# A change to a kernel

A Trainium2 kernel in raw Bass. Each change is traced through the code before it is run; then its result is given, and at the end why.

## The inputs

The reference program's inputs, by name, type and shape:

~~~text
L0_attn_x3d: float32 [16, 256, 128]
L0_attn_nu_log: float32 [32]
L0_attn_theta_log: float32 [32]
L0_attn_B_re: float32 [32, 128]
L0_attn_B_im: float32 [32, 128]
L0_attn_C_re: float32 [128, 32]
L0_attn_C_im: float32 [128, 32]
L0_attn_D_mat: float32 [128, 128]
L0_attn_W1: float32 [128, 512]
L0_attn_W2: float32 [512, 128]
L0_attn_res_logit: float32 []
L0_ffn_Wg: float32 [128, 8]
L0_ffn_W1: float32 [8, 128, 512]
L0_ffn_b1: float32 [8, 512]
L0_ffn_W2: float32 [8, 512, 128]
L0_ffn_b2: float32 [8, 128]
~~~

## The kernel

This version passes the check below. Parts that the changes do not touch are left out, as marked.

~~~python
from contextlib import ExitStack
import concourse.bass as bass
from concourse import mybir
P = 128
F32 = mybir.dt.float32
F32R = mybir.dt.float32r
U32 = mybir.dt.uint32
I32 = mybir.dt.int32
ALU = mybir.AluOpType
ACT = mybir.ActivationFunctionType
AX_X = mybir.AxisListType.X
D = 128
NS = 32
H = 512
HB = H // P
E = 8
CHUNK = 512
QT = CHUNK // P
ROW = D + 2
EPS = 1e-5
ROUND = 1.5 * 2.0**23
# ... lines 22 to 30 stand in the diff
        return
    eng.wait_ge(sem, value)
def build(nc, x, nu_log, theta_log, B_re, B_im, C_re, C_im, D_mat, W1, W2, res_logit,
          Wg, FW1, fb1, FW2, fb2, out):
    NSEQ, S, _ = x.shape
    T = NSEQ * S
    NCH = T // CHUNK
    NT = T // P
    assert sum(PARTS) == NCH
    tiles = [QT * n for n in PARTS]
# ... lines 41 to 43 left out
    MT = sum(slots)
# ... lines 45 to 47 left out
    x_t = x.rearrange("b s d -> (b s) d").rearrange("(c q p) d -> c p q d", q=QT, p=P)
    out_t = out.rearrange("b s d -> (b s) d").rearrange("(c q p) d -> c p q d", q=QT, p=P)
    ctx = ExitStack()
    with ctx:
        def sb(name, shape, dt=F32):
            return ctx.enter_context(nc.sbuf_tensor(name, shape, dt))
        def sem(name):
            return ctx.enter_context(nc.semaphore(name))
        slots_d = nc.dram_tensor("slots_d", [MT * SLOTS, ROW], F32, kind="Internal").ap()
        results_d = nc.dram_tensor("results_d", [2 * T + MT * SLOTS, D], F32, kind="Internal").ap()
        bank = [ctx.enter_context(nc.psum_tensor(f"bank{i}", [P, 512], F32)) for i in range(8)]
        XT_PS, BU_PS, Y_PS, Z_PS, R_PS, LG_PS = bank[0], bank[1], bank[2], bank[5], bank[6], bank[7]
        H_PS = [bank[3], bank[4]]
        XTB_PS, ZB_PS, YB_PS = bank[0], [bank[1], bank[2]], [bank[5], bank[6]]
        ident = sb("ident", [P, P])
        ones = sb("ones", [P, P])
        before = sb("before", [P, P])
        rev = sb("rev", [P, E])
        tok = sb("tok", [P, NT])
        dump = sb("dump", [P, MT * SQ])
        jio = sb("jio", [P, MMAX])
        restart = sb("restart", [P, E * NTP])
        zeros = sb("zeros", [P, 4 * ROW])
        base_e = sb("base_e", [P, 4])
        halves = sb("halves", [P, 4])
        minus = sb("minus", [P, 4])
# ... lines 74 to 81 stand in the diff
        gam = sb("gam", [P, 1])
        turn = sb("turn", [P, 4])
        late = sb("late", [P, 4 * CHUNK])
        early = sb("early", [P, 4 * P + 2 * NS + S + 2 * E])
        steps = early[:, 4 * P + 2 * NS:4 * P + 2 * NS + S]
        ph, ph2 = (late[:, n * CHUNK:(n + 1) * CHUNK].rearrange("p (a s) -> p a s", a=2) for n in range(2))
        cs = sb("cs", [P, 2, S])
        tin = sb("tin", [P, S])
        rdec = sb("rdec", [P, 2, S])
        sgl = sb("sgl", [P, 4])
        ball, dm = early[:, 0:P], early[:, P:2 * P]
        cc = early[:, 2 * P:4 * P].rearrange("p (a n) -> p a n", a=2)
        cre, cim = early[:, 4 * P:4 * P + NS], early[:, 4 * P + NS:4 * P + 2 * NS]
        bt_h, bt_l = sb("bt_h", [P, P], F32R), sb("bt_l", [P, P], F32R)
        dt_h, dt_l = sb("dt_h", [P, P], F32R), sb("dt_l", [P, P], F32R)
        wcs = sb("wcs", [P, 2, P])
        wuse = [sb(f"wuse{i}", [P, 4, H], F32R) for i in range(2)]
        w1_h, w1_l, w2_h, w2_l = (wuse[0][:, n, :] for n in range(4))
        wg = sb("wg", [P, E])
        wgc = sb("wgc", [P, E])
        fst = late[:, 2 * CHUNK:4 * CHUNK].rearrange("p (a h) -> p a h", a=2)
# ... lines 103 to 113 stand in the diff
        h32 = sb("h32", [P, 2, CHUNK])
        h_h, h_l = sb("h_h", [P, HB, CHUNK], F32R), sb("h_l", [P, HB, CHUNK], F32R)
        rt = sb("rt", [P, CHUNK])
        st6 = sb("st6", [P, QT, 6])
# ... lines 118 to 123 left out
        bst = rows[0:E, 0].rearrange("p t r -> p (t r)")[:, 0:H + D]
# ... lines 125 to 146 left out
        xbt_h = [xt_h[:, k, 0:SLOTS] for k in range(2)]
        xbt_l = [xt_l[:, k, 0:SLOTS] for k in range(2)]
        yt = rt
        wslot = sb("wslot", [P, MT * SQ])
        dest = sb("dest", [P, MT * SQ], U32)
        sent = rows[:, 1].rearrange("p t r -> p (t r)")
        y01 = sent[:, 0:4 * CHUNK].rearrange("p (k a q d) -> p k a q d", k=2, a=2, q=QT)
# ... lines 154 to 161 stand in the diff
            rt_ready row0_ready row1_ready lg_ready lg_sb
            hits_ready rank_ready rank_sb xin_ready xex_ready route_ready
            dispatched0 dispatched1 prefilled bias_loaded biasT_ready fbias_ready
            xTb_ready meta_ready wuse_ready xb_hi xb_lo preb_ready gelu_b hbh_ready hbh1_ready hbl_ready
            zb_ready yt_ready yT_ready yo_ready returned0 returned1
            f_sum f_r f_st f_mv f_ve f_rstd f_nmr f_res""".split()
        sm = {n: sem(n) for n in names}
        xr_loaded = [sem(f"xr_loaded{i}") for i in range(2)]
# ... lines 170 to 173 left out
        NFW = 2 * E
# ... lines 175 to 178 left out
        def fw_stage_in(n):
            return fst[:, n % 2, :] if n < E else fst[:, n % 2, :].rearrange("p (c d) -> p c d", c=HB)
        def fw_dst(n, part):
            place = 2 * (n // E) + part
            return fw[:, n % E, place * H:(place + 1) * H]
        def wait_loaded(eng, g, k):
            eng.wait_ge(xb_loaded[k], 8 * (g - k) + 16)
# ... lines 186 to 210 stand in the diff
                wait(sp, sm["fw_lo"], n - 1)
# ... lines 212 to 218 stand in the diff
                for n in range(2 * c + 2, min(2 * c + 4, NFW)):
                    weights(n)
            sp.wait_ge(sm["fw_lo"], NFW)
            for p in range(2):
                M, g0 = slots[p], slot0[p]
                sp.wait_ge(sm[f"dispatched{p}"], 16 * 2 * tiles[p])
                def load(g, k):
                    wait(sp, sm["xTb_ready"], g - 1)
                    wait(sp, sm["meta_ready"], g - 1)
                    sp.dma_start(xb[:, k], slots_d[bass.ds(g * SLOTS, SLOTS), :].rearrange("(q p) r -> p q r", p=P)).then_inc(xb_loaded[k], 16)
# ... lines 229 to 235 left out
            def results(c, k):
                for a in range(2):
                    src = results_d[bass.ds(c * CHUNK + a * T, CHUNK), :].rearrange("(q p) d -> p q d", p=P)
                    sp.dma_start(y01[:, k, a], src).then_inc(y01_loaded[k], 16)
            def store(c, k):
                sp.dma_start(out_t[c] if isinstance(c, int) else
                             out_t[bass.ds(c, 1)].rearrange("a p q d -> (a p) q d"), res[:, k]).then_inc(stored[k], 16)
            sp.wait_ge(sm["returned0"], 16 * SQ * slots[0])
            sp.wait_ge(sm["returned1"], 16 * SQ * slots[1])
            for k in range(2):
                results(k, k)
            with sp.Fori(0, NCH // 2 - 1) as i:
                for k in range(2):
                    sp.wait_ge(sm["f_res"], 2 * i + (k + 1))
                    store(2 * i + k, k)
                    results(2 * i + (k + 2), k)
            for k in range(2):
                sp.wait_ge(sm["f_res"], NCH - 1 + k)
# ... lines 254 to 295 stand in the diff
                pool.tensor_tensor(fw_dst(n, 1), fw_stage(n), fw_dst(n, 0).bitcast(F32), ALU.subtract).then_inc(sm["fw_lo"], 1)
            def norm(c):
                pool.wait_ge(sm["mv_ready"], QT * (c + 1))
                wait(pool, sm["row0_ready"], c)
                pool.tensor_tensor(var_e[:], mv[:, :, 1], epss[:, 0:4], ALU.add).then_inc(sm["ve_ready"], 1)
                pool.tensor_tensor(nmean[:], mv[:, :, 0], minus[:], ALU.mult)
                pool.wait_ge(sm["ve_ready"], c + 1)
                pool.tensor_tensor(rstd[:, QT * c:QT * (c + 1)], var_e[:], mhalves[:], ALU.pow).then_inc(sm["rstd_ready"], 1)
                pool.wait_ge(sm["rstd_ready"], c + 1)
                pool.tensor_tensor(nmr[:], nmean[:], rstd[:, QT * c:QT * (c + 1)], ALU.mult).then_inc(sm["nmr_ready"], 1)
            def dispatch(p, i):
                for k in range(2):
                    pool.indirect_dma_start(out=slots_d, out_offset=bass.IndirectOffsetOnAxis(ap=slot_i[:, k, i:i + 1], axis=0),
                                            in_=rows[:, k, i, :], in_offset=None).then_inc(sm[f"dispatched{p}"], 16)
            def send_back(p, j):
                g = slot0[p] + j
                pool.wait_ge(sm["yo_ready"], g + 1)
                for q in range(SQ):
                    pool.indirect_dma_start(out=results_d, out_offset=bass.IndirectOffsetOnAxis(ap=dest[:, SQ * g + q:SQ * g + q + 1], axis=0),
# ... lines 315 to 334 stand in the diff
                dispatch(1, i)
            for p in range(2):
                for j in range(slots[p]):
                    send_back(p, j)
            def final_norm(c):
                pool.wait_ge(sm["f_mv"], QT * (c + 1))
                wait(pool, sm["f_res"], c)
                pool.tensor_tensor(var_e[:], mv[:, :, 1], epss[:, 4:8], ALU.add).then_inc(sm["f_ve"], 1)
                pool.tensor_tensor(nmean[:], mv[:, :, 0], minus[:], ALU.mult)
                pool.wait_ge(sm["f_ve"], c + 1)
                pool.tensor_tensor(rstd[:, 0:QT], var_e[:], mhalves[:], ALU.pow).then_inc(sm["f_rstd"], 1)
                pool.wait_ge(sm["f_rstd"], c + 1)
                pool.tensor_tensor(nmr[:], nmean[:], rstd[:, 0:QT], ALU.mult).then_inc(sm["f_nmr"], 1)
            final_norm(0)
            with pool.Fori(1, NCH) as c:
# ... lines 350 to 368 stand in the diff
                    i = QT * c + q
                    last = act.activation(rows[:, 0, i, 0:D], R_PS[:, q * D:(q + 1) * D], ACT.Identity, bias=nmr[:, q:q + 1], scale=rstd[:, i:i + 1])
# ... lines 371 to 382 stand in the diff
                    wait(act, sm["hl_ready"], n - 1)
                    act.activation(h32[:, b % 2, :], H_PS[b % 2][:], ACT.Gelu_apprx_tanh).then_inc(sm["h_act"], 1)
# ... lines 385 to 405 stand in the diff
            rows_of(NCH - 1)
            softmax_exp(1)
            act.preload_act_table_set("gelu_and_others")
            def step(s, g, k, now, prev, nxt):
                if prev:
                    act.wait_ge(sm["zb_ready"], g)
                    wait(act, sm["yT_ready"], g - 1)
                    act.activation(yt[:, 0:SLOTS], ZB_PS[1 - k][:, 0:SLOTS], ACT.Identity,
                                   bias=buse[:, 1 - k, HB:HB + 1]).then_inc(sm["yt_ready"], 1)
                if now:
                    for b in range(HB):
                        act.wait_ge(sm["preb_ready"], HB * g + (b + 1))
                        wait(act, sm["hbl_ready"], HB * g + (b - 1))
                        act.activation(h32[:, b % 2, 0:SLOTS], H_PS[b % 2][:, 0:SLOTS], ACT.Gelu,
                                       bias=buse[:, k, b:b + 1]).then_inc(sm["gelu_b"], 1)
                        if b % 2 == 0:
                            act.wait_ge(sm["gelu_b"], HB * g + (b + 1))
                            wait(act, sm["zb_ready"], g)
                            act.copy(ht_h[b], h32[:, b % 2, 0:SLOTS]).then_inc(sm["hbh_ready"], 1)
                if nxt:
                    act.wait_ge(sm["xTb_ready"], g + 2)
                    wait(act, sm["preb_ready"], HB * g)
                    act.copy(xbt_h[1 - k], XTB_PS[:, 0:SLOTS]).then_inc(sm["xb_hi"], 1)
                if prev:
                    act.wait_ge(sm["yT_ready"], g)
                    act.wait_ge(sm["meta_ready"], g)
                    for q in range(SQ):
                        i = (g - 1) * SQ + q
                        w = wslot[:, i:i + 1] if isinstance(i, int) else wslot[:, bass.ds(i, 1)]
                        last = act.activation(row_of_yo(g - 1, q), YB_PS[1 - k][:, q * D:(q + 1) * D], ACT.Copy, scale=w)
# ... lines 436 to 451 left out
            def final_apply(c, k):
                act.wait_ge(sm["f_nmr"], c + 1)
                wait(act, stored[k], 8 * (c - k))
                for q in range(QT):
                    last = act.activation(res[:, k, q, :], r3[:, q, :], ACT.Identity, bias=nmr[:, q:q + 1], scale=rstd[:, q:q + 1])
                last.then_inc(sm["f_res"], 1)
# ... lines 458 to 463 left out
        def _(dve):
            chain = [0]
            def link(ins):
                chain[0] += 1
                ins.then_inc(sm["dve_link"], 1)
                dve.wait_ge(sm["dve_link"], chain[0])
            dve.wait_ge(sm["exps_ready"], 1)
            link(dve.tensor_scalar(turn[:, 0:1], exps[:, 0:1], 0.15915494309189535, None, ALU.mult))
            link(dve.tensor_scalar(turn[:, 1:2], turn[:, 0:1], ROUND, -ROUND, ALU.add, ALU.add))
# ... lines 473 to 494 stand in the diff
            dve.tensor_tensor(w1_l, aw_st[:, 0, :], w1_h.bitcast(F32), ALU.subtract)
            dve.tensor_tensor(w2_l, aw_st[:, 1, :], w2_h.bitcast(F32), ALU.subtract).then_inc(sm["w_ready"], 1)
            dve.wait_ge(sm["sig_exp"], 1)
# ... lines 498 to 516 stand in the diff
                return t.rearrange("p (a s) -> p a s", a=2)
# ... lines 518 to 526 stand in the diff
                dve.wait_ge(sm["p_ready"], c + 1)
                dve.tensor_tensor_scan(ut, rdec[:, :, :].rearrange("p a s -> p (a s)"), pt, 0.0, ALU.mult, ALU.add).then_inc(sm["u_ready"], 1)
            def turn_back(c, n):
                dve.wait_ge(sm["u_ready"], c + 1)
                wait(dve, sm["y_ready"], c)
                dve.tensor_tensor(two((qc, qs)[n]), two(ut), both(cs[:, n, :]), ALU.mult).then_inc(sm["q_ready"], 1)
            def hidden_low(c, b):
                dve.wait_ge(sm["hh_ready"], HB * c + b + 1)
                dve.tensor_tensor(h_l[:, b, :], h32[:, b % 2, :], h_h[:, b, :].bitcast(F32), ALU.subtract).then_inc(sm["hl_ready"], 1)
            def stats(c):
                dve.wait_ge(sm["rt_ready"], c + 1)
                for q in range(QT):
                    dve.bn_stats(st6[:, q, :], R_PS[:, q * D:(q + 1) * D]).then_inc(sm["st_ready"], 1)
            def aggregate(c):
                dve.wait_ge(sm["st_ready"], QT * (c + 1))
                wait(dve, sm["nmr_ready"], c)
                for q in range(QT):
                    dve.bn_aggr(mv[:, q, :], st6[:, q, :]).then_inc(sm["mv_ready"], 1)
# ... lines 545 to 572 stand in the diff
                dve.wait_ge(sm["lg_sb"], starts[p] + PARTS[p])
                dve.wait_ge(sm["rstd_ready"], starts[p] + PARTS[p])
                def over_e(t):
                    return t.rearrange("p (n a) -> p n a", a=1).to_broadcast([P, n, E])
                link(dve.tensor_tensor(lgp, lgp, over_e(rstd[:, t0:t0 + n]), ALU.mult))
                for k in range(2):
                    src = lgp if k == 0 else lg2[:, 0:n, :]
# ... lines 580 to 621 left out
                link(dve.tensor_tensor(cmp[:, 0:M, :], jio[:, 0:M].rearrange("p (m a) -> p m a", a=1).to_broadcast([P, M, E]),
                                       cnt[:, 3:4, :].to_broadcast([P, M, E]), ALU.is_ge))
                link(dve.tensor_reduce(ej[:, 0:M], cmp[:, 0:M, :], AX_X, ALU.add))
                link(dve.tensor_scalar(ej7[:, 0:M], ej[:, 0:M], float(E - 1), None, ALU.min))
                dve.tensor_copy(expert[:, g0:g0 + M], ej7[:, 0:M]).then_inc(sm["route_ready"], 1)
            x_split(0)
            turn_in(0)
# ... lines 629 to 639 stand in the diff
            route(1)
            def weights_of(g, k):
                at = expert[0:1, g:g + 1] if isinstance(g, int) else expert[0:1, bass.ds(g, 1)]
                e = dve.value_load(at, min_val=0, max_val=E - 1)
                wait(dve, sm["zb_ready"], g - 1)
                dve.tensor_copy(wuse[k][:, :, :].rearrange("p a h -> p (a h)"), fw[:, bass.ds(e, 1), :].rearrange("p a h -> p (a h)"))
                wait(dve, sm["yt_ready"], g - 1)
                dve.tensor_copy(buse[:, k, :], fbias[:, bass.ds(e, 1), :].rearrange("p a b -> p (a b)")).then_inc(sm["wuse_ready"], 1)
            def meta(g, k):
# ... lines 649 to 652 left out
                dve.tensor_copy(cut(wslot), xb[:, k, :, D + 1]).then_inc(sm["meta_ready"], 1)
            def x_low(g, k):
                dve.wait_ge(sm["xb_hi"], g + 1)
                dve.tensor_tensor(xbt_l[k], XTB_PS[:, 0:SLOTS], xbt_h[k].bitcast(F32), ALU.subtract).then_inc(sm["xb_lo"], 1)
# ... lines 657 to 677 left out
            def final(c, k):
                dve.wait_ge(y01_loaded[k], 16 * (c - k) + 32)
                wait(dve, sm["f_st"], QT * c)
                dve.tensor_tensor(r2[:, :, :], y01[:, k, 0], y01[:, k, 1], ALU.add).then_inc(sm["f_sum"], 1)
                dve.wait_ge(sm["f_sum"], c + 1)
                wait(dve, sm["f_res"], c)
                dve.tensor_tensor(r3[:, :, :], r2[:, :, :], rows[:, 0, bass.ds(QT * c, QT), 0:D], ALU.add).then_inc(sm["f_r"], 1)
# ... lines 685 to 693 left out
            with dve.Fori(1, NCH // 2) as i:
                for k in range(2):
                    final(2 * i + k, k)
        @block.tensor
# ... lines 698 to 714 stand in the diff
                return mm(out_, wl, xh, start=False, stop=stop)
            def x_transposed(c):
                pe.wait_ge(xr_loaded[c % 2], 16 * (c // 2 + 1))
                wait(pe, sm["xt_sb"], c)
                for q in range(QT):
                    last = pe.transpose(XT_PS[:, q * P:(q + 1) * P], xr[:, c % 2, q, :], ident[:])
                last.then_inc(sm["xT_ready"], 1)
            def inputs(c):
                pe.wait_ge(sm["x_lo"], c + 1)
                wait(pe, sm["p_ready"], c)
                products(BU_PS[:], bt_h[:], bt_l[:], xt_h[:, c % 2, :], xt_l[:, c % 2, :], True, True).then_inc(sm["bu_ready"], 1)
# ... lines 726 to 732 stand in the diff
                last.then_inc(sm["lg_ready"], 1)
            def r_transposed(c):
                wait(pe, sm["row0_ready"], c)
# ... lines 736 to 768 stand in the diff
            x_transposed(0)
# ... lines 770 to 783 stand in the diff
            ranks(1)
            def xt(g, k):
                wait_loaded(pe, g, k)
                wait(pe, sm["xb_lo"], g)
                for q in range(SQ):
                    last = pe.transpose(XTB_PS[:, q * P:(q + 1) * P], xb[:, k, q, 0:D], ident[:])
                last.then_inc(sm["xTb_ready"], 1)
            def step(s, g, k, now, prev, nxt):
                w1h, w1l, w2h, w2l = (wuse[k][:, n, :] for n in range(4))
                if now:
                    pe.wait_ge(sm["wuse_ready"], g + 1)
                    pe.wait_ge(sm["xb_lo"], g + 1)
                    for b in range(HB):
                        wait(pe, sm["gelu_b"], HB * g + (b - 1))
# ... lines 798 to 801 left out
                if prev:
                    pe.wait_ge(sm["yt_ready"], g)
                    wait(pe, sm["yo_ready"], g - 2)
                    for q in range(SQ):
                        last = pe.transpose(YB_PS[1 - k][:, q * D:(q + 1) * D], yt[:, q * P:(q + 1) * P], ident[:])
                    last.then_inc(sm["yT_ready"], 1)
                if now:
                    for b in range(HB):
                        pe.wait_ge(sm["hbl_ready"], HB * g + (b + 1))
                        last = products(ZB_PS[k][:, 0:SLOTS], w2h[:, b * D:(b + 1) * D], w2l[:, b * D:(b + 1) * D],
# ... lines 812 to 859 left out
~~~

## The check

Each version is built for the chip and then run in the instruction-level simulator with its race detector on. The run must end, and the outputs must be finite and agree with the reference within bounds. A version can fail by a data race, a semaphore race, a deadlock, NaN or inf, wrong values, a read of memory that it has not written, or a refusal by the build. The simulator fills memory that was never written with NaN and refuses most reads of bytes that still belong to an earlier tile.

## Change 1, to the kernel above

~~~diff
--- before.py
+++ after.py
@@ -22,9 +22,10 @@
 ROUND15 = 1.5 * 2.0**8
 TWO_PI = 6.283185
 BIG = 3.0e38
-PARTS = (3, 5)
+PARTS = (4, 4)
 SQ = 3
 SLOTS = SQ * P
+PADS = 3
 YO = 21
 def wait(eng, sem, value):
     if isinstance(value, int) and value <= 0:
@@ -74,8 +75,8 @@
         epss = sb("epss", [P, 8])
         scratch = sb("scratch", [P, 1])
         mhalves = sb("mhalves", [P, 4])
-        logs = sb("logs", [P, 2])
-        exps = sb("exps", [P, 2])
+        logs = sb("logs", [P, 4])
+        exps = sb("exps", [P, 4])
         negnu = sb("negnu", [P, 1])
         decay = sb("decay", [P, 1])
         om = sb("om", [P, 1])
@@ -103,11 +104,11 @@
         fw = sb("fw", [P, E, 4 * H], F32R)
         fbias = sb("fbias", [P, E, HB + 1])
         buse = sb("buse", [P, 2, HB + 1])
-        work = sb("work", [P, max(YO * SLOTS, 10 * CHUNK)])
+        work = sb("work", [P, max(YO * SLOTS, 11 * CHUNK)])
         pt, ut, qc, qs = (work[:, n * CHUNK:(n + 1) * CHUNK] for n in range(4))
         xr = work[:, 4 * CHUNK:6 * CHUNK].rearrange("p (k q d) -> p k q d", k=2, q=QT)
-        xt32 = work[:, 6 * CHUNK:8 * CHUNK].rearrange("p (k n) -> p k n", k=2)
-        aw_st = work[:, 8 * CHUNK:10 * CHUNK].rearrange("p (a h) -> p a h", a=2)
+        xt32 = work[:, 6 * CHUNK:9 * CHUNK].rearrange("p (k n) -> p k n", k=3)
+        aw_st = work[:, 9 * CHUNK:11 * CHUNK].rearrange("p (a h) -> p a h", a=2)
         yo = work[:, 0:YO * SLOTS].rearrange("p (m q d) -> p m q d", m=YO, q=SQ)
         xt_h, xt_l = sb("xt_h", [P, 2, CHUNK], F32R), sb("xt_l", [P, 2, CHUNK], F32R)
         y_h, y_l = sb("y_h", [P, CHUNK], F32R), sb("y_l", [P, CHUNK], F32R)
@@ -154,8 +155,8 @@
         res = sent[:, 4 * CHUNK:6 * CHUNK].rearrange("p (k q d) -> p k q d", k=2, q=QT)
         r2 = sent[:, 6 * CHUNK:7 * CHUNK].rearrange("p (q d) -> p q d", q=QT)
         r3 = zeros[:, 0:CHUNK].rearrange("p (q d) -> p q d", q=QT)
-        names = """zero_ready const_ready par_loaded aw_loaded
-            exps_ready negnu_ready decay_ready om_ready gam_ready dve_link pool_link sig_exp cs_ready
+        names = """zero_ready const_ready par_loaded b_loaded aw_loaded
+            exps_ready negnu_ready decay_ready om_ready gam_ready dve_link pool_link ones_ready sig_exp cs_ready
             tables_ready ball_ready cc_ready setup_t setup_sb w_ready wgm_ready wgc_ready fw_hi fw_lo
             xT_ready xt_sb x_hi x_lo bu_ready p_ready u_ready q_ready y_ready y_hi y_lo
             pre_a h_act hh_ready hl_ready z_ready r_ready st_ready mv_ready ve_ready rstd_ready nmr_ready
@@ -186,25 +187,22 @@
         block = ctx.enter_context(nc.Block())
         @block.sync
         def _(sp):
-            for c in range(2):
-                sp.dma_start(xr[:, c], x_t[c]).then_inc(xr_loaded[c], 16)
+            def over_states(src):
+                return bass.AP(tensor=src.tensor, offset=0, ap=[[0, 4], [1, NS], [1, 1]])
+            sp.dma_start(logs[:, 0:1], over_states(theta_log)).then_inc(sm["par_loaded"], 16)
+            sp.dma_start(logs[:, 1:2], over_states(nu_log)).then_inc(sm["par_loaded"], 16)
+            sp.dma_start(logs[:, 2:3], bass.AP(tensor=res_logit.tensor, offset=0, ap=[[0, P], [1, 1]])).then_inc(sm["par_loaded"], 16)
             for k in range(4):
-                rng = slice(k * NS, (k + 1) * NS)
-                sp.dma_start(logs[rng, 0:1], theta_log.rearrange("(n a) -> n a", a=1)).then_inc(sm["par_loaded"], 16)
-                sp.dma_start(logs[rng, 1:2], nu_log.rearrange("(n a) -> n a", a=1)).then_inc(sm["par_loaded"], 16)
-                sp.dma_start(ball[rng, :], B_re if k in (0, 3) else B_im).then_inc(sm["par_loaded"], 16)
-            sp.dma_start(cre[:], C_re).then_inc(sm["par_loaded"], 16)
-            sp.dma_start(cim[:], C_im).then_inc(sm["par_loaded"], 16)
-            sp.dma_start(dm[:], D_mat).then_inc(sm["par_loaded"], 16)
-            sp.dma_start(sgl[:, 0:1], bass.AP(tensor=res_logit.tensor, offset=0, ap=[[0, P], [1, 1]])).then_inc(sm["par_loaded"], 16)
-            sp.dma_start(wg[:], Wg).then_inc(sm["par_loaded"], 16)
+                sp.dma_start(ball[k * NS:(k + 1) * NS, :], B_re if k in (0, 3) else B_im).then_inc(sm["b_loaded"], 16)
+            sp.dma_start(xr[:, 0], x_t[0]).then_inc(xr_loaded[0], 16)
+            sp.dma_start(cre[:], C_re).then_inc(sm["b_loaded"], 16)
+            sp.dma_start(cim[:], C_im).then_inc(sm["b_loaded"], 16)
+            sp.dma_start(dm[:], D_mat).then_inc(sm["b_loaded"], 16)
+            sp.dma_start(xr[:, 1], x_t[1]).then_inc(xr_loaded[1], 16)
             sp.dma_start(aw_st[:, 0, :], W1).then_inc(sm["aw_loaded"], 16)
             sp.dma_start(aw_st[:, 1, :].rearrange("p (c d) -> p c d", c=HB),
                          W2.rearrange("(c p) d -> p c d", p=P)).then_inc(sm["aw_loaded"], 16)
-            sp.wait_ge(sm["zero_ready"], 1)
-            n = MT * SQ // 4
-            sp.dma_start(slots_d.rearrange("(p a b) r -> p a (b r)", p=P, b=4),
-                         zeros[:, :].rearrange("p (a n) -> p a n", a=1).to_broadcast([P, n, 4 * ROW])).then_inc(sm["prefilled"], 16)
+            sp.dma_start(wg[:], Wg).then_inc(sm["bias_loaded"], 16)
             sp.dma_start(bst[:, 0:H], fb1).then_inc(sm["bias_loaded"], 16)
             sp.dma_start(bst[:, H:H + D], fb2).then_inc(sm["bias_loaded"], 16)
             def weights(n):
@@ -212,7 +210,14 @@
                 sp.dma_start(fw_stage_in(n), fw_src(n)).then_inc(fst_loaded[n % 2], 16)
             for n in range(2):
                 weights(n)
+            n = MT * SQ // 4
+            sp.wait_ge(sm["zero_ready"], 1)
+            padding = slots_d.rearrange("(p a b) r -> p a (b r)", p=P, b=4)
             for c in range(NCH):
+                if c < PADS:
+                    sp.dma_start(padding[:, n * c // PADS:n * (c + 1) // PADS],
+                                 zeros[:, :].rearrange("p (a n) -> p a n", a=1).to_broadcast([P, n * (c + 1) // PADS - n * c // PADS, 4 * ROW])
+                                 ).then_inc(sm["prefilled"], 16)
                 if c + 2 < NCH:
                     sp.wait_ge(sm["xT_ready"], c + 1)
                     sp.dma_start(xr[:, c % 2], x_t[c + 2]).then_inc(xr_loaded[c % 2], 16)
@@ -254,42 +259,41 @@
                 store(NCH - 2 + k, k)
             for k in range(2):
                 sp.wait_ge(stored[k], 16 * (NCH // 2))
-            sp.wait_ge(sm["prefilled"], 16)
+            sp.wait_ge(sm["prefilled"], 16 * PADS)
         @block.gpsimd
         def _(pool):
+            pool.memset(ident[:], 0.0).then_inc(sm["pool_link"], 1)
+            pool.memset(base_e[:], 2.718281828459045)
+            pool.memset(minus[:], -1.0)
+            pool.memset(halves[:], 0.5)
+            pool.memset(mhalves[:], -0.5).then_inc(sm["pool_link"], 1)
+            pool.iota(steps[:], [[1, S]], base=0, channel_multiplier=0, allow_small_or_imprecise_dtypes=True).then_inc(sm["const_ready"], 1)
+            pool.wait_ge(sm["par_loaded"], 16 * 3)
+            pool.wait_ge(sm["pool_link"], 2)
+            pool.tensor_tensor(exps[:, 0:2], base_e[:, 0:2], logs[:, 0:2], ALU.pow).then_inc(sm["exps_ready"], 1)
+            pool.wait_ge(sm["exps_ready"], 1)
+            pool.tensor_tensor(negnu[:], exps[:, 1:2], minus[:, 0:1], ALU.mult).then_inc(sm["negnu_ready"], 1)
+            pool.wait_ge(sm["negnu_ready"], 1)
+            pool.tensor_tensor(decay[:], base_e[:, 0:1], negnu[:], ALU.pow).then_inc(sm["decay_ready"], 1)
+            pool.affine_select(out=ident[:], in_=ident[:], compare_op=ALU.not_equal, fill=1.0, base=0,
+                               pattern=[[-1, P]], channel_multiplier=1).then_inc(sm["const_ready"], 1)
+            pool.wait_ge(sm["om_ready"], 1)
+            pool.tensor_tensor(gam[:], om[:], halves[:, 0:1], ALU.pow).then_inc(sm["gam_ready"], 1)
+            pool.tensor_tensor(exps[:, 2:3], logs[:, 2:3], minus[:, 0:1], ALU.mult).then_inc(sm["pool_link"], 1)
+            pool.wait_ge(sm["pool_link"], 3)
+            pool.tensor_tensor(sgl[:, 1:2], base_e[:, 0:1], exps[:, 2:3], ALU.pow).then_inc(sm["sig_exp"], 1)
             pool.memset(zeros[:], 0.0).then_inc(sm["zero_ready"], 1)
-            pool.memset(ident[:], 0.0).then_inc(sm["pool_link"], 1)
             pool.memset(ones[:], 1.0).then_inc(sm["pool_link"], 1)
             pool.memset(restart[:], 1.0).then_inc(sm["pool_link"], 1)
-            pool.memset(base_e[:], 2.718281828459045)
-            pool.memset(halves[:], 0.5)
-            pool.memset(minus[:], -1.0)
             pool.memset(epss[:, 0:4], EPS / 4)
-            pool.memset(epss[:, 4:8], EPS)
-            pool.memset(mhalves[:], -0.5).then_inc(sm["pool_link"], 1)
-            pool.iota(steps[:], [[1, S]], base=0, channel_multiplier=0, allow_small_or_imprecise_dtypes=True).then_inc(sm["const_ready"], 1)
-            pool.wait_ge(sm["par_loaded"], 16 * 17)
-            pool.wait_ge(sm["pool_link"], 4)
-            pool.tensor_tensor(exps[:], base_e[:, 0:2], logs[:], ALU.pow).then_inc(sm["exps_ready"], 1)
-            pool.wait_ge(sm["exps_ready"], 1)
-            pool.tensor_scalar(negnu[:], exps[:, 1:2], -1.0, None, ALU.mult).then_inc(sm["negnu_ready"], 1)
-            pool.wait_ge(sm["negnu_ready"], 1)
-            pool.tensor_tensor(decay[:], base_e[:, 0:1], negnu[:], ALU.pow).then_inc(sm["decay_ready"], 1)
-            pool.wait_ge(sm["om_ready"], 1)
-            pool.tensor_tensor(gam[:], om[:], halves[:, 0:1], ALU.pow).then_inc(sm["gam_ready"], 1)
-            pool.affine_select(out=ident[:], in_=ident[:], compare_op=ALU.not_equal, fill=1.0, base=0,
-                               pattern=[[-1, P]], channel_multiplier=1).then_inc(sm["const_ready"], 1)
-            for a, b, src, sign in ((0, 0, cre, 1.0), (0, 1, cim, -1.0), (1, 0, cim, -1.0), (1, 1, cre, -1.0)):
-                dstv = cc[:, a, :].rearrange("p (r b n) -> p r b n", r=2, b=2)[:, :, b, :]
-                pool.tensor_scalar(dstv, src[:, :].rearrange("p (a n) -> p a n", a=1).to_broadcast([P, 2, NS]),
-                                   sign, None, ALU.mult).then_inc(sm["cc_ready"], 1)
+            pool.memset(epss[:, 4:8], EPS).then_inc(sm["ones_ready"], 1)
+            pool.wait_ge(sm["pool_link"], 5)
             pool.affine_select(out=before[:], in_=ones[:], compare_op=ALU.is_gt, fill=0.0, base=0,
                                pattern=[[1, P]], channel_multiplier=-1).then_inc(sm["const_ready"], 1)
             pool.iota(rev[:], [[-1, E]], base=E, channel_multiplier=0, allow_small_or_imprecise_dtypes=True)
             pool.iota(tok[:], [[P, NT]], base=0, channel_multiplier=1, allow_small_or_imprecise_dtypes=True)
             pool.iota(dump[:], [[P, MT * SQ]], base=2 * T, channel_multiplier=1, allow_small_or_imprecise_dtypes=True)
             pool.iota(jio[:], [[1, MMAX]], base=0, channel_multiplier=0, allow_small_or_imprecise_dtypes=True)
-            pool.wait_ge(sm["pool_link"], 3)
             pool.memset(restart[:, :].rearrange("p (e t) -> p e t", e=E)[:, :, 0:1], 0.0).then_inc(sm["const_ready"], 1)
             def weights(n):
                 pool.wait_ge(sm["fw_hi"], n + 1)
@@ -315,20 +319,20 @@
                                             in_=yo[:, g % YO, q, :], in_offset=None).then_inc(sm[f"returned{p}"], 16)
             routed = PARTS[0] + 1
             first = 0
-            for c in range(NCH + 1):
+            for c in range(NCH + 2):
                 for n in range(2 * c, min(2 * c + 2, NFW)):
                     weights(n)
                 if c > routed:
                     if c == routed + 1:
-                        pool.wait_ge(sm["prefilled"], 16)
+                        pool.wait_ge(sm["prefilled"], 16 * PADS)
                         pool.wait_ge(sm["route_ready"], 1)
                         pool.wait_ge(sm["row1_ready"], PARTS[0])
-                    last = tiles[0] * (c - routed) // (NCH - 1 - routed) if c < NCH else tiles[0]
+                    last = tiles[0] * (c - routed) // (NCH + 1 - routed)
                     for i in range(first, last):
                         dispatch(0, i)
                     first = last
-                if c:
-                    norm(c - 1)
+                if c >= 2:
+                    norm(c - 2)
             pool.wait_ge(sm["route_ready"], 2)
             pool.wait_ge(sm["row1_ready"], NCH)
             for i in range(tile0[1], NT):
@@ -350,19 +354,13 @@
                 final_norm(c)
         @block.scalar
         def _(act):
-            act.wait_ge(sm["par_loaded"], 16 * 17)
-            act.activation(sgl[:, 1:2], sgl[:, 0:1], ACT.Exp, scale=-1.0).then_inc(sm["sig_exp"], 1)
-            act.wait_ge(sm["tables_ready"], 1)
-            act.activation(cs[:, :, :].rearrange("p a s -> p (a s)"), ph[:, :, :].rearrange("p a s -> p (a s)"),
-                           ACT.Sin, scale=TWO_PI).then_inc(sm["cs_ready"], 1)
-            act.preload_act_table_set("gelu_apprx_tanh_and_others")
             def weights(n):
                 act.wait_ge(fst_loaded[n % 2], 16 * (n // 2 + 1))
                 act.copy(fw_dst(n, 0), fw_stage(n)).then_inc(sm["fw_hi"], 1)
             def x_copy(c):
                 act.wait_ge(sm["xT_ready"], c + 1)
-                wait(act, sm["r_ready"], c - 1)
-                act.copy(xt32[:, c % 2, :], XT_PS[:]).then_inc(sm["xt_sb"], 1)
+                wait(act, sm["r_ready"], c - 2)
+                act.copy(xt32[:, c % 3, :], XT_PS[:]).then_inc(sm["xt_sb"], 1)
             def rows_of(c):
                 act.wait_ge(sm["nmr_ready"], c + 1)
                 for q in range(QT):
@@ -371,12 +369,11 @@
                 last.then_inc(sm["row0_ready"], 1)
                 act.wait_ge(sm["row0_ready"], c + 1)
                 act.copy(rows[:, 1, QT * c:QT * (c + 1), 0:D], rows[:, 0, QT * c:QT * (c + 1), 0:D]).then_inc(sm["row1_ready"], 1)
-            def chunk(c):
+            def y_high(c):
                 act.wait_ge(sm["y_ready"], c + 1)
                 wait(act, sm["pre_a"], HB * c)
                 act.copy(y_h[:], Y_PS[:]).then_inc(sm["y_hi"], 1)
-                if c >= 2:
-                    rows_of(c - 2)
+            def chunk(c):
                 for b in range(HB):
                     n = HB * c + b
                     act.wait_ge(sm["pre_a"], n + 1)
@@ -385,21 +382,33 @@
                     act.wait_ge(sm["h_act"], n + 1)
                     wait(act, sm["z_ready"], c)
                     act.copy(h_h[:, b, :], h32[:, b % 2, :]).then_inc(sm["hh_ready"], 1)
-                if c + 2 < NCH:
-                    x_copy(c + 2)
+                    if b == 1 and c + 2 < NCH:
+                        x_copy(c + 2)
+                if c >= 2:
+                    rows_of(c - 2)
+                if c + 1 < NCH:
+                    y_high(c + 1)
+                for n in range(2 * c, min(2 * c + 2, NFW)):
+                    weights(n)
             def softmax_exp(p):
                 act.wait_ge(sm["xin_ready"], p + 1)
                 n = tiles[p] * (E + 1)
                 act.activation(xex[:, 0:n], xin[:, 0:n], ACT.Exp).then_inc(sm["xex_ready"], 1)
+            act.wait_ge(sm["b_loaded"], 16 * 7)
+            for a, b, src, sign in ((0, 0, cre, 1.0), (0, 1, cim, -1.0), (1, 0, cim, -1.0), (1, 1, cre, -1.0)):
+                places = cc[:, a, :].rearrange("p (r b n) -> p r b n", r=2, b=2)[:, :, b, :]
+                act.activation(places, src[:, :].rearrange("p (a n) -> p a n", a=1).to_broadcast([P, 2, NS]),
+                               ACT.Copy, scale=sign).then_inc(sm["cc_ready"], 1)
+            act.wait_ge(sm["tables_ready"], 1)
+            act.activation(cs[:, :, :].rearrange("p a s -> p (a s)"), ph[:, :, :].rearrange("p a s -> p (a s)"),
+                           ACT.Sin, scale=TWO_PI).then_inc(sm["cs_ready"], 1)
+            act.preload_act_table_set("gelu_apprx_tanh_and_others")
             x_copy(0)
             x_copy(1)
-            for n in range(2):
-                weights(n)
+            y_high(0)
             for c in range(NCH):
                 chunk(c)
-                for n in range(2 * c + 2, min(2 * c + 4, NFW)):
-                    weights(n)
-                if c == PARTS[0]:
+                if c == PARTS[0] + 1:
                     softmax_exp(0)
                     act.preload_act_table_set("gelu_apprx_tanh_and_others")
             rows_of(NCH - 2)
@@ -473,22 +482,25 @@
             link(dve.tensor_tensor(turn[:, 0:1], turn[:, 0:1], turn[:, 1:2], ALU.subtract))
             link(dve.tensor_scalar(turn[:, 2:3], turn[:, 0:1], ROUND15, -ROUND15, ALU.add, ALU.add))
             link(dve.tensor_tensor(turn[:, 3:4], turn[:, 0:1], turn[:, 2:3], ALU.subtract))
+            dve.wait_ge(sm["decay_ready"], 1)
+            link(dve.tensor_tensor(om[:], decay[:], decay[:], ALU.mult))
+            dve.tensor_scalar(om[:], om[:], -1.0, 1.0, ALU.mult, ALU.add).then_inc(sm["om_ready"], 1)
             dve.wait_ge(sm["const_ready"], 1)
             link(dve.tensor_scalar(ph[:, 0, :], steps[:], turn[:, 2:3], None, ALU.mult))
             link(dve.tensor_scalar(ph2[:, 0, :], ph[:, 0, :], ROUND, -ROUND, ALU.add, ALU.add))
             link(dve.tensor_tensor(ph[:, 1, :], ph[:, 0, :], ph2[:, 0, :], ALU.subtract))
             link(dve.scalar_tensor_tensor(out=ph2[:, 1, :], in0=steps[:], scalar=turn[:, 3:4], in1=ph[:, 1, :], op0=ALU.mult, op1=ALU.add))
             dve.tensor_scalar(ph2[:, 0, :], ph2[:, 1, :], 0.25, None, ALU.add)
-            dve.wait_ge(sm["decay_ready"], 1)
-            link(dve.tensor_tensor(om[:], decay[:], decay[:], ALU.mult))
-            dve.tensor_scalar(om[:], om[:], -1.0, 1.0, ALU.mult, ALU.add).then_inc(sm["om_ready"], 1)
             link(dve.tensor_scalar(cs[:, :, :], ph2[:, :, :], ROUND, -ROUND, ALU.add, ALU.add))
             dve.tensor_tensor(ph[:, :, :], ph2[:, :, :], cs[:, :, :], ALU.subtract).then_inc(sm["tables_ready"], 1)
             link(dve.tensor_scalar(rdec[:, :, :], ph2[:, :, :], 0.0, decay[:, 0:1], ALU.mult, ALU.add))
             link(dve.memset(rdec[:, :, 0:1], 0.0))
-            dve.wait_ge(sm["gam_ready"], 1)
-            link(dve.tensor_scalar(ball[:], ball[:], gam[:, 0:1], None, ALU.mult))
-            dve.tensor_scalar(ball[96:P, :], ball[96:P, :], -1.0, None, ALU.mult).then_inc(sm["ball_ready"], 1)
+            dve.wait_ge(sm["setup_t"], 1)
+            dve.tensor_copy(bt_h[:], Z_PS[:, 0:P])
+            dve.tensor_copy(dt_h[:], Z_PS[:, P:2 * P])
+            link(dve.tensor_copy(wcs[:, :, :].rearrange("p a n -> p (a n)"), Z_PS[:, 2 * P:4 * P]))
+            dve.tensor_tensor(bt_l[:], Z_PS[:, 0:P], bt_h[:].bitcast(F32), ALU.subtract)
+            dve.tensor_tensor(dt_l[:], Z_PS[:, P:2 * P], dt_h[:].bitcast(F32), ALU.subtract).then_inc(sm["setup_sb"], 1)
             dve.wait_ge(sm["aw_loaded"], 32)
             dve.tensor_copy(w1_h, aw_st[:, 0, :])
             link(dve.tensor_copy(w2_h, aw_st[:, 1, :]))
@@ -498,19 +510,11 @@
             link(dve.tensor_scalar(sgl[:, 2:3], sgl[:, 1:2], 1.0, None, ALU.add))
             link(dve.reciprocal(sgl[:, 3:4], sgl[:, 2:3]))
             link(dve.tensor_scalar(sgl[:, 2:3], sgl[:, 3:4], 0.5, None, ALU.mult))
-            dve.wait_ge(sm["setup_t"], 1)
-            dve.tensor_copy(bt_h[:], Z_PS[:, 0:P])
-            dve.tensor_copy(dt_h[:], Z_PS[:, P:2 * P])
-            link(dve.tensor_copy(wcs[:, :, :].rearrange("p a n -> p (a n)"), Z_PS[:, 2 * P:4 * P]))
-            dve.tensor_tensor(bt_l[:], Z_PS[:, 0:P], bt_h[:].bitcast(F32), ALU.subtract)
-            dve.tensor_tensor(dt_l[:], Z_PS[:, P:2 * P], dt_h[:].bitcast(F32), ALU.subtract).then_inc(sm["setup_sb"], 1)
-            dve.wait_ge(sm["wgm_ready"], 1)
-            dve.scalar_tensor_tensor(out=wgc[:], in0=LG_PS[:, 0:E], scalar=-1.0 / D, in1=wg[:], op0=ALU.mult, op1=ALU.add).then_inc(sm["wgc_ready"], 1)
-            dve.wait_ge(sm["biasT_ready"], 1)
-            dve.tensor_copy(fbias[:, :, :].rearrange("p e b -> p b e"), H_PS[0][:, 0:E * (HB + 1)].rearrange("p (b e) -> p b e", e=E)).then_inc(sm["fbias_ready"], 1)
             dve.wait_ge(sm["cs_ready"], 1)
-            dve.tensor_copy(tin[0:64, :], cs[0:64, 0, :])
-            link(dve.tensor_copy(tin[64:P, :], cs[64:P, 1, :]))
+            dve.wait_ge(sm["gam_ready"], 1)
+            link(dve.tensor_scalar(gam[96:P, :], gam[96:P, :], -1.0, None, ALU.mult))
+            dve.tensor_scalar(tin[0:64, :], cs[0:64, 0, :], gam[0:64, 0:1], None, ALU.mult)
+            link(dve.tensor_scalar(tin[64:P, :], cs[64:P, 1, :], gam[64:P, 0:1], None, ALU.mult))
             def both(t):
                 return t.rearrange("p (a s) -> p a s", a=1).to_broadcast([P, 2, S])
             def two(t):
@@ -518,9 +522,9 @@
             def x_split(c):
                 dve.wait_ge(sm["xt_sb"], c + 1)
                 wait(dve, sm["y_ready"], c - 1)
-                dve.tensor_copy(xt_h[:, c % 2, :], xt32[:, c % 2, :]).then_inc(sm["x_hi"], 1)
+                dve.tensor_copy(xt_h[:, c % 2, :], xt32[:, c % 3, :]).then_inc(sm["x_hi"], 1)
                 dve.wait_ge(sm["x_hi"], c + 1)
-                dve.tensor_tensor(xt_l[:, c % 2, :], xt32[:, c % 2, :], xt_h[:, c % 2, :].bitcast(F32), ALU.subtract).then_inc(sm["x_lo"], 1)
+                dve.tensor_tensor(xt_l[:, c % 2, :], xt32[:, c % 3, :], xt_h[:, c % 2, :].bitcast(F32), ALU.subtract).then_inc(sm["x_lo"], 1)
             def turn_in(c):
                 dve.wait_ge(sm["bu_ready"], c + 1)
                 dve.tensor_tensor(two(pt), two(BU_PS[:, :]), both(tin[:, :]), ALU.mult).then_inc(sm["p_ready"], 1)
@@ -545,28 +549,32 @@
             def logits(c):
                 dve.wait_ge(sm["lg_ready"], c + 1)
                 dve.tensor_copy(lg[:, QT * c:QT * (c + 1), :].rearrange("p q e -> p (q e)"), LG_PS[:, 0:QT * E]).then_inc(sm["lg_sb"], 1)
-            def chunk(c):
+            def y_low(c):
                 dve.wait_ge(sm["y_hi"], c + 1)
                 dve.tensor_tensor(y_l[:], Y_PS[:], y_h[:].bitcast(F32), ALU.subtract).then_inc(sm["y_lo"], 1)
+            def chunk(c):
                 if c + 1 < NCH:
                     turn_in(c + 1)
                     turn_back(c + 1, 0)
                 hidden_low(c, 0)
                 if c + 1 < NCH:
                     turn_back(c + 1, 1)
-                for b in range(1, HB):
-                    hidden_low(c, b)
+                hidden_low(c, 1)
+                if c + 2 < NCH:
+                    x_split(c + 2)
+                hidden_low(c, 2)
+                if c >= 2:
+                    stats(c - 2)
+                    aggregate(c - 2)
                 if c >= 1:
-                    stats(c - 1)
                     logits(c - 1)
+                hidden_low(c, 3)
+                if c + 1 < NCH:
+                    y_low(c + 1)
                 dve.wait_ge(sm["z_ready"], c + 1)
                 wait(dve, sm["rt_ready"], c)
-                dve.scalar_tensor_tensor(out=rt[:], in0=Z_PS[:], scalar=sgl[:, 2:3], in1=xt32[:, c % 2, :],
+                dve.scalar_tensor_tensor(out=rt[:], in0=Z_PS[:], scalar=sgl[:, 2:3], in1=xt32[:, c % 3, :],
                                          op0=ALU.mult, op1=ALU.add).then_inc(sm["r_ready"], 1)
-                if c >= 1:
-                    aggregate(c - 1)
-                if c + 2 < NCH:
-                    x_split(c + 2)
             def route(p):
                 n, t0, M, g0 = tiles[p], tile0[p], slots[p], slot0[p]
                 lgp = lg[:, t0:t0 + n, :]
@@ -629,11 +637,18 @@
             turn_back(0, 0)
             turn_back(0, 1)
             x_split(1)
+            dve.wait_ge(sm["wgm_ready"], 1)
+            dve.scalar_tensor_tensor(out=wgc[:], in0=LG_PS[:, 0:E], scalar=-1.0 / D, in1=wg[:], op0=ALU.mult, op1=ALU.add).then_inc(sm["wgc_ready"], 1)
+            dve.wait_ge(sm["biasT_ready"], 1)
+            dve.tensor_copy(fbias[:, :, :].rearrange("p e b -> p b e"), H_PS[0][:, 0:E * (HB + 1)].rearrange("p (b e) -> p b e", e=E)).then_inc(sm["fbias_ready"], 1)
+            y_low(0)
             dve.wait_ge(sm["const_ready"], 4)
             for c in range(NCH):
                 chunk(c)
-                if c == PARTS[0]:
+                if c == PARTS[0] + 1:
                     route(0)
+            stats(NCH - 2)
+            aggregate(NCH - 2)
             stats(NCH - 1)
             logits(NCH - 1)
             aggregate(NCH - 1)
@@ -698,17 +713,12 @@
         def _(pe):
             mm = pe.matmul
             pe.wait_ge(sm["const_ready"], 2)
-            pe.wait_ge(sm["ball_ready"], 1)
+            pe.wait_ge(sm["b_loaded"], 16 * 7)
             pe.wait_ge(sm["cc_ready"], 4)
             pe.transpose(Z_PS[:, 0:P], ball[:], ident[:])
             pe.transpose(Z_PS[:, P:2 * P], dm[:], ident[:])
             pe.transpose(Z_PS[:, 2 * P:3 * P], cc[:, 0, :], ident[:])
             pe.transpose(Z_PS[:, 3 * P:4 * P], cc[:, 1, :], ident[:]).then_inc(sm["setup_t"], 1)
-            mm(LG_PS[:, 0:E], ones[:], wg[:], start=True, stop=True).then_inc(sm["wgm_ready"], 1)
-            pe.wait_ge(sm["bias_loaded"], 32)
-            for b in range(HB + 1):
-                last = pe.transpose(H_PS[0][:, b * E:(b + 1) * E], bst[:, b * P:(b + 1) * P], ident[0:E, 0:E])
-            last.then_inc(sm["biasT_ready"], 1)
             def products(out_, wh, wl, xh, xl, start, stop):
                 mm(out_, wh, xh, start=start, stop=False)
                 mm(out_, wh, xl, start=False, stop=False)
@@ -726,7 +736,7 @@
             def logits(c):
                 pe.wait_ge(sm["r_ready"], c + 1)
                 wait(pe, sm["lg_sb"], c)
-                if c == PARTS[0]:
+                if c == PARTS[0] + 1:
                     pe.wait_ge(sm["rank_sb"], 1)
                 for q in range(QT):
                     last = mm(LG_PS[:, q * E:(q + 1) * E], rt[:, q * P:(q + 1) * P], wgc[:], start=True, stop=True)
@@ -736,33 +746,40 @@
                 for q in range(QT):
                     last = pe.transpose(R_PS[:, q * D:(q + 1) * D], rt[:, q * P:(q + 1) * P], ident[:])
                 last.then_inc(sm["rt_ready"], 1)
-            def chunk(c):
+            def outputs(c):
                 wait(pe, sm["y_lo"], c)
                 pe.wait_ge(sm["q_ready"], 2 * c + 2)
                 mm(Y_PS[:], wcs[:, 0, :], qc, start=True, stop=False)
                 mm(Y_PS[:], wcs[:, 1, :], qs, start=False, stop=False)
                 products(Y_PS[:], dt_h[:], dt_l[:], xt_h[:, c % 2, :], xt_l[:, c % 2, :], False, True).then_inc(sm["y_ready"], 1)
-                if c + 1 < NCH:
-                    inputs(c + 1)
-                if c >= 1:
-                    logits(c - 1)
-                    r_transposed(c - 1)
+            def chunk(c):
                 pe.wait_ge(sm["y_lo"], c + 1)
                 for b in range(HB):
                     wait(pe, sm["h_act"], HB * c + b - 1)
                     products(H_PS[b % 2][:], w1_h[:, b * P:(b + 1) * P], w1_l[:, b * P:(b + 1) * P], y_h[:], y_l[:],
                              True, True).then_inc(sm["pre_a"], 1)
-                if c == PARTS[0] + 1:
-                    pass
-                if c + 2 < NCH:
-                    x_transposed(c + 2)
+                    if b == 1:
+                        if c == PARTS[0] + 2:
+                            ranks(0)
+                        if c + 2 < NCH:
+                            x_transposed(c + 2)
+                    if b == 2 and c >= 1:
+                        logits(c - 1)
                 wait(pe, sm["r_ready"], c)
                 for b in range(HB):
+                    if b == HB - 1:
+                        if c + 1 < NCH:
+                            outputs(c + 1)
+                        if c >= 1:
+                            r_transposed(c - 1)
                     pe.wait_ge(sm["hl_ready"], HB * c + b + 1)
                     last = products(Z_PS[:], w2_h[:, b * D:(b + 1) * D], w2_l[:, b * D:(b + 1) * D], h_h[:, b, :], h_l[:, b, :],
                                     b == 0, b == HB - 1)
                 last.then_inc(sm["z_ready"], 1)
+                if c + 2 < NCH:
+                    inputs(c + 2)
             def ranks(p):
+                pe.wait_ge(sm["const_ready"], 4)
                 pe.wait_ge(sm["hits_ready"], p + 1)
                 mm(LG_PS[:, 0:E], before[:], cnt[:, 0, :], start=True, stop=True)
                 mm(LG_PS[:, E:2 * E], ones[:], cnt[:, 0, :], start=True, stop=True).then_inc(sm["rank_ready"], 1)
@@ -770,14 +787,19 @@
             x_transposed(1)
             pe.wait_ge(sm["setup_sb"], 1)
             inputs(0)
+            pe.wait_ge(sm["ones_ready"], 1)
+            pe.wait_ge(sm["bias_loaded"], 48)
+            mm(LG_PS[:, 0:E], ones[:], wg[:], start=True, stop=True).then_inc(sm["wgm_ready"], 1)
+            for b in range(HB + 1):
+                last = pe.transpose(H_PS[0][:, b * E:(b + 1) * E], bst[:, b * P:(b + 1) * P], ident[0:E, 0:E])
+            last.then_inc(sm["biasT_ready"], 1)
+            outputs(0)
+            inputs(1)
             pe.wait_ge(sm["w_ready"], 1)
             pe.wait_ge(sm["wgc_ready"], 1)
             pe.wait_ge(sm["fbias_ready"], 1)
             for c in range(NCH):
                 chunk(c)
-                if c == PARTS[0]:
-                    pe.wait_ge(sm["const_ready"], 4)
-                    ranks(0)
             pe.wait_ge(sm["r_ready"], NCH)
             logits(NCH - 1)
             r_transposed(NCH - 1)
~~~

### Trace

1. Hunks in the diff's order.
 - Constants: `PARTS = (4, 4)`, new `PADS = 3`.
 - `logs`, `exps` widen to 4 columns.
 - `work` is `max(YO * SLOTS, 11 * CHUNK)`; `xt32` gets three slots; `aw_st` moves up one chunk.
 - Names: `b_loaded` and `ones_ready` added.
 - SP: parameters loaded through `over_states`, B/C/D on `b_loaded`, `wg` on `bias_loaded`, `prefilled` in three DMAs.
 - Pool: setup reordered, the `cc` work removed, sigmoid power added; main loop runs `NCH + 2` trips with `norm(c - 2)`.
 - ACT: Exp removed, `cc` added, `y_high` split out, `x_copy` moved inside `chunk`, `rows_of` moved late, `weights` moved to the end of `chunk`.
 - DVE: `gam` moves from `ball` into `tin`; `y_low`, `stats`, `aggregate`, `logits`, `x_split` move; `route(0)` comes after chunk 5.
 - PE: setup waits on `b_loaded`; `outputs` split out; `ranks(0)` goes inside chunk 6; `inputs(c + 2)` ends a chunk.

2. Space and views. `YO * SLOTS` is 21·384 = 8064 elements and `11 * CHUNK` is 5632, so `work` keeps its size. `xt32` takes 3072..4608 and `aw_st` 4608..5632, disjoint from `xr` at 2048..3072. The padding slices for c = 0, 1, 2 run from 0 to n//3, to 2n//3, to n, and cover everything. SP's last wait and Pool's wait both use `16 * PADS` = 48, matching three increments of 16.

3. Parameter loads. Does each count match? `par_loaded` gets theta, nu and res_logit: 48 = `16 * 3`. `b_loaded` gets four ball rows, cre, cim and dm: seven, 112 = `16 * 7`. `bias_loaded` gets wg, fb1, fb2: 48, as PE waits. The source of `over_states` has dims 4, 32, 1 against a 128 by 1 destination: 128 elements on each side. Whether the builder matches such shapes is not printed, so nothing rests on it.

4. Pool setup. `pool_link` goes to 1 by the ident memset, 2 by mhalves, 3 by `exps[:, 2:3]`, 4 by ones, 5 by restart. The waits for 2, 3 and 5 sit after exactly those increments. `exps[:, 2:3]` reads column 2 of `logs`, which res_logit filled. `const_ready` still goes steps, ident, before, restart; DVE's wait of 1, PE's of 2 and the later 4 agree. DVE sends `om_ready` after only `decay_ready`, so Pool's wait on it has no circle.

5. Sign and scale. `ball` previously had rows 96..127 negated and every row multiplied by gam. Now `gam[96:P, :]` is negated under `link`, and `tin` is multiplied by `gam` per partition. `turn_in` multiplies the products of B by `tin`, so the same row factor arrives one stage later. This closes algebraically.

6. `xt32` with three slots. `x_copy(c)` waits `r_ready` c − 2, so the residual of chunk c − 3, the former user of slot c % 3, is finished. For c = 3 that is `r_ready` 1, from chunk 0. `x_split(2)` sits in DVE chunk 0 after `hidden_low(0, 1)`; `x_copy(2)` sits in ACT chunk 0 after the `hh_ready` of b = 1; PE's `x_transposed(2)` follows the b = 1 product. No circle there.

7. Y and R banks. `outputs(c + 1)` waits `y_lo` c + 1, after both readers of `Y_PS`. `y_high(c + 1)` waits `pre_a` 4(c + 1), so `y_h` is free. `r_transposed(c - 1)` waits `row0_ready` c − 1, which `rows_of(c - 2)` in ACT chunk c must deliver. At c = 2 PE therefore needs `rows_of(0)`, and ACT needs `nmr_ready` 1 from Pool's `norm(0)`. Pool's place for that norm needs a run by hand.

8. Pool's main loop against ACT. Pool trip c begins
 `for n in range(2 * c, min(2 * c + 2, NFW)): weights(n)`, whose body starts `pool.wait_ge(sm["fw_hi"], n + 1)`. Only afterwards does `if c >= 2: norm(c - 2)` come. NFW = 2·8 = 16.
 ACT raises `fw_hi` in its own `weights(n)`. The removed lines ran weights 0 and 1 before the loop and `range(2 * c + 2, min(2 * c + 4, NFW))` after chunk c. Now `range(2 * c, min(2 * c + 2, NFW))` closes `chunk(c)`, after `rows_of(c - 2)` and `y_high(c + 1)`.
 - Trip 0: ACT chunk 0 has no `rows_of`; weights 0, 1 raise `fw_hi` to 2. Pool trip 0 needs 1 and 2: met.
 - Trip 1: ACT chunk 1 has no `rows_of`; `fw_hi` becomes 4. Pool trip 1 needs 3 and 4, and runs no norm.
 - Trip 2: Pool's `weights(4)` needs `fw_hi` 5. ACT chunk 2 reaches `rows_of(0)` first: `act.wait_ge(sm["nmr_ready"], c + 1)` needs 1. `nmr_ready` is raised in `norm(0)`, which stands behind `weights(4)` and `weights(5)` on Pool.

9. Could anything break that circle? Could `fw_hi` already be 5? ACT's calls before chunk 2 are weights 0 to 3, giving 4, and the pre-loop calls were deleted. Could `norm(0)` run earlier? Trips 0 and 1 fail `c >= 2`. Pool and ACT each take their stream in program order, so neither can skip its own wait: the Trainium skill's ScalarE/VectorE/GpSimdE queues are strict FIFO, and each engine has its own instruction stream. In the old order, weights 4 and 5 were converted after ACT chunk 1, before the `rows_of(0)` of chunk 2, and `norm(0)` was in Pool trip 1, so no circle existed. The new code closes one: ACT waits for Pool's `nmr_ready`, Pool waits for ACT's `fw_hi`.

10. Is trip 2 reached? Startup: PE `inputs(0)`, the wg and bias products, then `outputs(0)`, which needs `q_ready` 2 from DVE's two `turn_back(0, …)`, all ahead of DVE's `wgm_ready` wait. ACT's `y_high(0)` follows `y_ready` 1, and DVE's `y_low(0)` follows that. Chunk 0 skips rows, logits and transposes of earlier chunks. In chunk 1, `logits(0)` and `r_transposed(0)` need `r_ready` 1 and no rows. SP's `weights(n)` waits `fw_lo` n − 1, which Pool's trips 0 and 1 supply. So chunk 2 is entered.

11. Remaining places. `ranks(0)` in PE chunk 6 waits `hits_ready` from `route(0)` after DVE chunk 5, and `logits(5)` in the same chunk waits `rank_sb`; order is consistent. `inputs(c + 2)` waits `p_ready` c + 2, supplied by `turn_in(c + 1)` in DVE chunk c.

12. Weighing: the circle of step 8 holds on every schedule, in chunk 2 of 8. The shape question of step 3 is open but unsupported as a refusal. The forecast is a hang: ACT at `nmr_ready` ≥ 1 and Pool at `fw_hi` ≥ 5, with PE and DVE stopping behind them.

Verdict before the run: it deadlocks (chance of passing: 3 in 100).

### Result

The version failed with a data race.

~~~text
RaceCondition: Single-core race (core 0)
READ(late) without proper synchronization with prior op WRITE(late) which is DVE instruction #12, but this READ is only synchronized with DVE instructions through #11.
Prior Instruction I-2010 : DVE TensorScalarPtr wait:S[dve_link]>=10 out=[dt.float32@late_set+512:[[2048, 128], [1, 256]]] in=[dt.float32@late_set+768:[[2048, 128], [1, 256]], 0.25] op0=AluOpType.add reverse0=False op1=AluOpType.bypass reverse1=False apply_transpose=False is_tensor_scalar_addr=False is_scalar_tensor_tensor=False is_tensor_tensor_scan=False negate_second_output=False 
Current Instruction I-2011 : DVE TensorScalarPtr out=[dt.float32@cs_set:[[512, 128], [1, 512]]] in=[dt.float32@late_set+512:[[2048, 128], [1, 512]], 12582912, -12582912] op0=AluOpType.add reverse0=False op1=AluOpType.add reverse1=False apply_transpose=False is_tensor_scalar_addr=False is_scalar_tensor_tensor=False is_tensor_tensor_scan=False negate_second_output=False  update:S[dve_link]++1
~~~

## Trying a fix

I-2010 is the add of 0.25 into `ph2[:, 0, :]`, DVE #12; I-2011 reads `ph2` into `cs`. With `om` moved up, the links count five on `turn`, one on `om`, four on the tables: I-2010's `dve_link` >= 10 covers only the scalar_tensor_tensor, #11. Previously the linked `om` multiply stood between add and read, and its wait covered the add. Moving those lines set the race off; the add needs its own `link`, which keeps `om` early. Behind it waits the circle of step 8: Pool's `weights(4)` needs `fw_hi` 5, which ACT raises after `rows_of(0)`, which needs `norm(0)`. Running `norm(c - 2)` first in Pool's trip cuts it and keeps ACT's late `weights`. No other printed unlinked setup write is read by DVE without a later covering wait.

~~~diff
--- before.py
+++ after.py
@@ -321,4 +321,6 @@
             first = 0
             for c in range(NCH + 2):
+                if c >= 2:
+                    norm(c - 2)
                 for n in range(2 * c, min(2 * c + 2, NFW)):
                     weights(n)
@@ -332,6 +334,4 @@
                         dispatch(0, i)
                     first = last
-                if c >= 2:
-                    norm(c - 2)
             pool.wait_ge(sm["route_ready"], 2)
             pool.wait_ge(sm["row1_ready"], NCH)
@@ -491,5 +491,5 @@
             link(dve.tensor_tensor(ph[:, 1, :], ph[:, 0, :], ph2[:, 0, :], ALU.subtract))
             link(dve.scalar_tensor_tensor(out=ph2[:, 1, :], in0=steps[:], scalar=turn[:, 3:4], in1=ph[:, 1, :], op0=ALU.mult, op1=ALU.add))
-            dve.tensor_scalar(ph2[:, 0, :], ph2[:, 1, :], 0.25, None, ALU.add)
+            link(dve.tensor_scalar(ph2[:, 0, :], ph2[:, 1, :], 0.25, None, ALU.add))
             link(dve.tensor_scalar(cs[:, :, :], ph2[:, :, :], ROUND, -ROUND, ALU.add, ALU.add))
             dve.tensor_tensor(ph[:, :, :], ph2[:, :, :], cs[:, :, :], ALU.subtract).then_inc(sm["tables_ready"], 1)
~~~

The added link makes DVE wait for 11 after the add, and later links count themselves. `norm(c - 2)` needs `mv_ready` from DVE chunk c and `row0_ready` c - 2 from ACT chunk c - 1; neither needs Pool's weights of trip c, so the circle opens. SP's staging waits trace back to trip c - 1. The left-out slot counts, buffer reuse and aliases under `PARTS = (4, 4)` could still hide a further fault, but the printed waits favour passing. Chance of passing: 77 in 100.

The patched version produced NaN or inf.

~~~text
NonfiniteError: slots_d has 7280 nan elements, 14.583333333333334%
~~~

### A second try, on top of the first

The run shows that the race and the circle no longer stop it; a second fault that they hid now shows. The message counts 7280 NaN elements, 14.58 percent of 49920, which is one `SLOTS` load of 384 rows by `ROW` 130: whole rows, 56 of them, never written. Step 2 took `n` as fixed, but SP's own loop `for n in range(2 * c + 2, ...)` rebinds it. Padding at c = 0 uses `MT * SQ // 4`; at c = 1, `n` is 3 and the slice is 1:2; at c = 2, `n` is 5 and the slice is 3:5. Everything above the first third stays unpadded, while `prefilled` still reaches 48. Moving the padding inside that loop set it off. The block count needs a name of its own, so that the three slices meet.

~~~diff
--- before.py
+++ after.py
@@ -211,11 +211,12 @@
             for n in range(2):
                 weights(n)
-            n = MT * SQ // 4
+            blocks = MT * SQ // 4
             sp.wait_ge(sm["zero_ready"], 1)
             padding = slots_d.rearrange("(p a b) r -> p a (b r)", p=P, b=4)
             for c in range(NCH):
                 if c < PADS:
-                    sp.dma_start(padding[:, n * c // PADS:n * (c + 1) // PADS],
-                                 zeros[:, :].rearrange("p (a n) -> p a n", a=1).to_broadcast([P, n * (c + 1) // PADS - n * c // PADS, 4 * ROW])
+                    lo, hi = blocks * c // PADS, blocks * (c + 1) // PADS
+                    sp.dma_start(padding[:, lo:hi],
+                                 zeros[:, :].rearrange("p (a n) -> p a n", a=1).to_broadcast([P, hi - lo, 4 * ROW])
                                  ).then_inc(sm["prefilled"], 16)
                 if c + 2 < NCH:
~~~

With `blocks` fixed the slices are 0 to a third, to two thirds, to the end, so every row is zero or dispatched before it is loaded. Count and semaphore stay: three increments, 48, and Pool waits for them before the first scatter. The run already got through the eight chunks to a slot load, which makes an early hang unlikely. The expert phase under the new `PARTS`, with its left-out lines, has not been seen to finish and is the remaining risk. Chance of passing: 88 in 100.

The patched version passed the check.

The run confirms the three mends together under the check; the patched version was not run on a chip. It cures the faults and keeps what the change set out to do: it adds one DVE wait, and Pool's `weights` of a trip now follow `norm(c - 2)`. No run tested the moved `norm` alone.

## Why change 1 failed

The deciding rule is the Trainium skill's: the DRAIN does not make a same-engine read-after-write safe. Its measured stale cases are a per-partition scalar operand and the tail of the preceding write. This full-tile read is neither, so whether a chip would return stale data here is unclear and not run.

The second fault follows Python's rule: a `for` rebinds its name in the enclosing function, and the slices are computed only as the kernel is built.

The trace in hindsight. No step visited the phase block. Step 1 listed DVE's hunk by `gam` moving into `tin`, and step 4 took the moved `om` lines only for the absence of a circle. Neither asked what their leaving made neighbours.

Step 12 ranked the hang first, though this pair runs in setup, before chunk 2.

Steps 8 and 9 still hold by the code. That hang itself never showed in a run: the race came first, and the first try moved `norm(c - 2)` ahead of `weights(n)` together with the `link`.

Step 2 was false about the padding slices covering everything; its sizes and wait counts hold. The first try left those lines alone, and its run reported NaN in `slots_d`. With `blocks` in place of `n` the patched version passed.

To carry over. When linked instructions are moved out of a DVE sequence, check every unlinked write before the gap against its new next reader, since a same-engine read-after-write on DVE needs a completion wait or an explicit drain. When a Python name is now used across loop trips, check that no inner loop rebinds it.
